# A change to a kernel

A Trainium2 kernel in raw Bass. Each change is traced through the code before it is run; then its result is given, and at the end why.

## The inputs

From the reference program:

~~~python
kernel_name = 'mk_decoder_preln_d1_seqx_r8_6e1b73'
~~~

The reference program's inputs, by name, type and shape:

~~~text
x: float32 [8, 128, 512]
ctx_4096: float32 [8, 128, 512]
itok_BxS2_0_2047: int32 [8, 128]
L0_attn_Wq_down: float32 [512, 64]
L0_attn_Wq_up: float32 [64, 512]
L0_attn_Wq_rope: float32 [512, 8192]
L0_attn_Wkv_down: float32 [512, 64]
L0_attn_Wk_up: float32 [64, 512]
L0_attn_Wv_up: float32 [64, 512]
L0_attn_Wk_rope: float32 [512, 64]
L0_attn_Wo: float32 [512, 512]
L0_xattn_Wq: float32 [512, 512]
L0_xattn_Wk: float32 [512, 128]
L0_xattn_Wv: float32 [512, 128]
L0_xattn_Wo: float32 [512, 512]
L0_ffn_gate_w: float32 [8, 512]
L0_ffn_base_w: float32 [512, 512]
L0_ffn_base_b: float32 [512]
L0_ffn_lora_A: float32 [8, 16, 512]
L0_ffn_lora_B: float32 [8, 512, 16]
~~~

## The kernel

This version passes the check below. Parts that the changes do not touch are left out, as marked.

~~~python
import math
from contextlib import ExitStack
import concourse.bass as bass
from concourse import mybir
F32 = mybir.dt.float32
F16 = mybir.dt.float16
I32 = mybir.dt.int32
ALU = mybir.AluOpType
ACT = mybir.ActivationFunctionType
AX = mybir.AxisListType
P = 128
B, S, DM = 8, 128, 512
TOK = B * S
KT = DM // P
HALF = TOK // 2
EPS = 1e-5
WS = 256.0
H, HD, RD, LAT = 128, 4, 64, 64
GH = 4
NG = H // GH
HT = H // KT
GW = GH * RD
CR = 3 * HD
CROW = RD
MROW = RD + GH * CR
MS = 16.0
ATT_SCALE = float(HD + RD) ** -0.5
VC = HD + 1
XH, NKV, XD_, THETA = 32, 8, 16, 10000.0
REP = XH // NKV
HF = XD_ // 2
XT_H = P // XD_
XS = float(XD_) ** -0.5
XVC = XD_ + 1
KW = NKV * XD_
NU = B * KT
TWO_PI = (6.28125, 0.0019340515136718750, 1.2556659146e-06)
MAGIC = 1.5 * 2 ** 23
E, R, SCALING = 8, 16, 2.0
AG = E * R + E
def build(nc, x, ctxT, pos, wdkr, wup, wvup, wqr, wo, xwq, xwkv, xwo, bw, ag, lb, bb, out):
    es = ExitStack()
    with es:
        def sem(name):
            return es.enter_context(nc.semaphore(name))
        top = [(nc.sbuf_base + 63) // 64 * 64]
        size = {F32: 4, F16: 2, I32: 4}
        def sb(name, shape, dt=F32):
            n = size[dt]
            for s in shape[1:]:
                n *= s
            at = top[0]
            top[0] = at + (n + 63) // 64 * 64
            return nc.alloc_sbuf_tensor_at(name, shape, dt, offset=at)
        xs = sb("xs", [P, B, DM])
        ident = sb("ident", [P, P])
# ... lines 57 to 63 left out
        krc = sb("krc", [P, B, NKV, XD_])
        xv = sb("xv", [P, B, NKV, XVC])
        xwo_sb = sb("xwo_sb", [P, KT, DM])
        bw_raw = sb("bw_raw", [P, KT, DM])
        ag_raw = sb("ag_raw", [P, KT, AG])
        posi = sb("posi", [P, B], I32)
        posf = sb("posf", [P, B])
        invf = sb("invf", [P, HF])
        ang = sb("ang", [P, B, HF])
        turns = sb("turns", [P, B, HF])
        red = sb("red", [P, 2, B, HF])
        sincos = sb("sincos", [P, 2, B, HF])
        cosq = sb("cosq", [P, B, HF])
        sinq = sb("sinq", [P, B, 2, HF])
        cosk = sb("cosk", [P, B, HF])
        sink = sb("sink", [P, B, 2, HF])
        mask = sb("mask", [P, XT_H])
        before = sb("before", [P, E, E])
        phase = top[0]
        XTh = sb("XTh", [P, KT, TOK], F16)
        XTl = sb("XTl", [P, KT, TOK], F16)
        Wraw = sb("Wraw", [P, 2, KT, GW])
        Wh = sb("Wh", [P, 2, KT, GW], F16)
        Wl = sb("Wl", [P, 2, KT, GW], F16)
        QC = sb("QC", [P, 2, 2, GH, HALF], F16)
        t2_at = top[0]
        QS = sb("QS", [P, 2, 2, GH, HALF], F16)
        KC = sb("KC", [P, 2, TOK], F16)
        KS = sb("KS", [P, TOK], F16)
        pr_at = top[0]
        PR = sb("PR", [P, B, GH * S])
        v_at = top[0]
        V = sb("V", [P, B, H, VC])
        Vg = sb("Vg", [P, 2, B, 32])
        os_at = top[0]
        OS = sb("OS", [P, 2, GH * S])
# ... lines 100 to 115 left out
        U = sb("U", [P, KT, TOK])
        SU = sb("SU", [P, KT, TOK])
# ... lines 118 to 125 left out
        ctx_raw = sb("ctx_raw", [P, KT, TOK])
        CTh = sb("CTh", [P, KT, TOK], F16)
        CTl = sb("CTl", [P, KT, TOK], F16)
        top[0] = phase
        lb_sb = sb("lb_sb", [P, DM])
        bias = sb("bias", [P, DM])
        Wxh = sb("Wxh", [P, KT, DM], F16)
        Wxl = sb("Wxl", [P, KT, DM], F16)
        bwh = sb("bwh", [P, KT, DM], F16)
        bwl = sb("bwl", [P, KT, DM], F16)
        agh = sb("agh", [P, KT, AG], F16)
        agl = sb("agl", [P, KT, AG], F16)
        kr = sb("kr", [P, B, NKV, REP, XD_])
        pn = sb("pn", [P, 3, 2, DM])
        Ah = sb("Ah", [P, 3, 2, KT, S], F16)
        Al = sb("Al", [P, 3, 2, KT, S], F16)
        rt = sb("rt", [P, 2, DM])
        qr = sb("qr", [P, 2, DM])
        KQ = sb("KQ", [P, 3, 2, P])
        KD = sb("KD", [P, 2, XT_H, S])
        xm = sb("xm", [P, 4, REP])
        XP = sb("XP", [P, 4, REP, S])
        XPT = sb("XPT", [P, 2, REP, S])
        rz = sb("rz", [P, XT_H])
        O2 = sb("O2", [P, 2, DM])
        O2T = sb("O2T", [P, 2, KT, S])
        lg = sb("lg", [P, E])
        ex = sb("ex", [P, E])
        mx = sb("mx", [P, 1])
        gt = sb("gt", [P, E, E])
        eq = sb("eq", [P, E, E])
        rank = sb("rank", [P, E])
        low = sb("low", [P, 2, E * R])
        lowT = sb("lowT", [P, 2, S])
        assert top[0] <= end1 - 4 * KT * TOK * 2
        PS = es.enter_context(nc.psum_tensor("PS", [P, 8, 512], F32))
        YD = nc.dram_tensor("q_content_parts", [H, CR, TOK], F16, kind="Internal").ap()
        XD = nc.dram_tensor("k_content_parts", [H, CR, TOK], F16, kind="Internal").ap()
        OD = nc.dram_tensor("head_outputs", [NG, GH * VC, GH, B, S], F32, kind="Internal").ap()
        s_x, s_wd, s_up, s_wo = sem("x_in"), sem("wd_in"), sem("up_in"), sem("wo_in")
        s_zero, s_fill, s_id = sem("zeroed"), sem("filled"), sem("ident_ready")
        s_con = sem("constants")
        s_dch, s_pch = sem("dve_chain"), sem("pool_chain")
        s_wds = sem("wd_split")
        s_c, s_ce, s_kl, s_kc = sem("c_ready"), sem("c_out"), sem("k_low"), sem("k_copied")
        s_u, s_uh, s_ul, s_uv = sem("up_ready"), sem("up_high"), sem("up_low"), sem("v_out")
        s_yx = sem("content_stored")
        s_w = [sem("w_in0"), sem("w_in1")]
        s_ws = sem("w_split")
# ... lines 175 to 185 left out
        s_wx, s_ctx, s_pos, s_ffn = sem("xw_in"), [sem(f"ctx_in{k}") for k in range(KT)], sem("pos_in"), sem("ffn_in")
        s_red, s_sc = sem("angles_ready"), sem("sincos_ready")
        s_kw, s_kvh, s_kvl = sem("kvw_in"), sem("ctx_high"), sem("ctx_low")
        s_kv, s_kvo, s_kvr, s_kx = sem("kv_ready"), sem("kv_out"), sem("k_roped"), sem("k_spread")
        s_xh, s_xl = sem("weights_high"), sem("weights_low")
        n_var = [sem(f"var_ready{n}") for n in range(3)]
        n_sd = [sem(f"rstd_ready{n}") for n in range(3)]
        n_xn = [sem(f"normed{n}") for n in range(3)]
        n_tp = [sem(f"normed_turned{n}") for n in range(3)]
        n_th = [sem(f"normed_high{n}") for n in range(3)]
        n_tl = [sem(f"normed_low{n}") for n in range(3)]
        s_xq, s_xqp, s_xqr = sem("xq_ready"), sem("xq_read"), sem("xq_roped")
        s_xt, s_kq, s_kd = sem("kq_turned"), sem("kq_out"), sem("kd_ready")
        s_s, s_xm, s_ex, s_pt, s_pe = sem("xs_ready"), sem("xmax_ready"), sem("xexp_ready"), sem("pT_ready"), sem("pT_out")
        s_xo, s_xon = sem("xo_ready"), sem("xo_out")
        s_ot, s_oT, s_o2, s_x2 = sem("oT_ready"), sem("oT_out"), sem("o2_ready"), sem("x2_ready")
        s_xb, s_lg, s_lge, s_ge = sem("bias_added"), sem("low_ready"), sem("logits_out"), sem("low_out")
        s_gx, s_gy = sem("gate_ready"), sem("gate_exp")
        s_lw, s_lt, s_lT, s_f, s_x3 = sem("low_weighted"), sem("lowT_ready"), sem("lowT_out"), sem("ffn_ready"), sem("x3_ready")
        bF = (6, 7)
        FIRST, LAST = -2 * KT, (B + 2) * KT
        bQ, bA, bB, bM, bO = (0, 1), (2, 3), (4, 5), 6, 7
        block = es.enter_context(nc.Block())
        def steps(eng, step, first, last, before, after):
            for g in before:
                step(g, g % 2)
            with eng.Fori(0, (last - first + 1) // 2) as i:
                step(2 * i + first, 1)
                step(2 * i + first + 1, 0)
            for g in after:
                step(g, g % 2)
        @block.sync
        def _(sp):
# ... lines 219 to 243 left out
            def contents(g, par):
                for j in range(GH):
                    r = CROW + CR * j
                    sp.dma_start(QC[r:r + CR, par, :, j, :], YD[bass.ds(g * GH + j, 1)].rearrange("h r k -> (h r) k")
                                 ).then_inc(s_y[par], 16)
                sp.dma_start(KC[CROW:MROW, par, :], XD[bass.ds(g * GH, GH)].rearrange("h r k -> (h r) k")
                             ).then_inc(s_y[par], 16)
            def q_again(g, par, t):
                sp.wait_ge(s_qh, 8 * g + 4 * (t + 1))
                sp.dma_start(QS[RD:P, par, t], QC[0:RD, par, t]).then_inc(s_qd[t], 16)
            def maxima(g, par, t):
                sp.wait_ge(s_me, 2 * g + t + 1)
                sp.dma_start(QC[MROW:MROW + 1, par, t], mT[:, t, :]).then_inc(s_md[t], 16)
            def outputs(g, t):
                sp.wait_ge(s_oe, 2 * g + t + 1)
                for b in range(4):
                    sp.dma_start(OD[bass.ds(g, 1), :, :, 4 * t + b, :].rearrange("a r j q -> (a r) j q"),
                                 OS[32 * b:32 * b + GH * VC, t, :]).then_inc(s_od[t], 16)
# ... lines 262 to 283 left out
            def gather(T):
                for t in range(2):
                    sp.wait_ge(s_od[t], 64 * (T + 1) * NG // KT)
                src = OD[T * NG // KT:(T + 1) * NG // KT].rearrange("g r j b q -> g r j (b q)")
                for j in range(GH):
                    rows = slice(j * P // GH, (j + 1) * P // GH)
                    sums = src[:, VC * j + HD:VC * (j + 1), j, :].to_broadcast([NG // KT, HD, TOK])
                    sp.dma_start(U[rows, T, :], src[:, VC * j:VC * j + HD, j, :]).then_inc(s_ud[T], 16)
                    sp.dma_start(SU[rows, T, :], sums).then_inc(s_ud[T], 16)
            steps(sp, step, 1, 24, [-1, 0], [])
# ... lines 294 to 300 left out
            sp.dma_start(lb_sb[:], lb).then_inc(s_ffn, 16)
            sp.dma_start(bias[:], bb.to_broadcast([P, DM])).then_inc(s_ffn, 16)
            for b in range(B):
                sp.wait_ge(s_x3, b + 1)
# ... lines 305 to 307 left out
        def _(pool):
            nc.gpsimd.memset(ident[:], 0.0).then_inc(s_pch, 1)
            pool.wait_ge(s_pch, 1)
            nc.gpsimd.affine_select(out=ident[:], in_=ident[:], compare_op=ALU.not_equal, fill=1.0,
                                    base=0, pattern=[[-1, P]], channel_multiplier=1).then_inc(s_id, 1)
            pool.wait_ge(s_id, 1)
            nc.gpsimd.memset(QC[RD:P], 0.0).then_inc(s_zero, 1)
            pool.wait_ge(s_zero, 1)
            nc.gpsimd.memset(KC[96:P], MS).then_inc(s_zero, 1)
            pool.wait_ge(s_zero, 2)
            nc.gpsimd.memset(Vg[:], 0.0).then_inc(s_zero, 1)
            nc.gpsimd.memset(power[:], -0.5)
            nc.gpsimd.memset(xv[:, :, :, XD_], 1.0)
            nc.gpsimd.memset(wscale[:], WS).then_inc(s_zero, 1)
            for i in range(HF):
                nc.gpsimd.memset(invf[:, i:i + 1], 1.0 / THETA ** (2 * i / XD_))
            nc.gpsimd.memset(before[:], 1.0)
            nc.gpsimd.memset(mask[:], 1.0).then_inc(s_con, 1)
            pool.wait_ge(s_con, 1)
            nc.gpsimd.affine_select(out=mask[:], in_=mask[:], compare_op=ALU.is_ge, fill=0.0, base=0,
                                    pattern=[[-XD_, XT_H]], channel_multiplier=1).then_inc(s_con, 1)
            nc.gpsimd.affine_select(out=before[:], in_=before[:], compare_op=ALU.is_gt, fill=0.0, base=0,
                                    pattern=[[1, E], [-1, E]], channel_multiplier=0).then_inc(s_con, 1)
            pool.wait_ge(s_con, 2)
            nc.gpsimd.affine_select(out=mask[:], in_=mask[:], compare_op=ALU.is_ge, fill=0.0, base=XD_ - 1,
                                    pattern=[[XD_, XT_H]], channel_multiplier=-1).then_inc(s_con, 1)
            pool.wait_ge(n_var[0], 1)
            nc.gpsimd.tensor_tensor(rstd[:, 0], rstd[:, 0], power[:].to_broadcast([P, B]), ALU.pow).then_inc(n_sd[0], 1)
            pool.wait_ge(s_kv, B)
            pool.wait_ge(s_kvr, B)
            nc.gpsimd.memset(V[:, :, :, HD], 1.0).then_inc(s_zero, 1)
            def split(g, par):
                if not isinstance(g, int) or g >= 2:
                    pool.wait_ge(s_q, 4 * (g - 1))
                pool.wait_ge(s_w[par], 8 * (g - par) + 16)
                scale = wscale[:].to_broadcast([P, KT, GW])
                nc.gpsimd.tensor_tensor(Wh[:, par], Wraw[:, par], scale, ALU.mult).then_inc(s_pch, 1)
                pool.wait_ge(s_pch, 2 * g + 2)
                nc.gpsimd.tensor_tensor(Wraw[:, par], Wraw[:, par], scale, ALU.mult).then_inc(s_pch, 1)
                pool.wait_ge(s_pch, 2 * g + 3)
                nc.gpsimd.tensor_tensor(Wl[:, par], Wraw[:, par], Wh[:, par], ALU.subtract).then_inc(s_ws, 1)
            def values(g, par):
                if not isinstance(g, int) or g >= 2:
                    pool.wait_ge(s_pv, 2 * (g - 1))
                nc.gpsimd.tensor_copy(
                    Vg[:, par, :, 0:GH * VC],
                    V[:].rearrange("p b h c -> p b (h c)")[:, :, bass.ds(g * (GH * VC), GH * VC)]).then_inc(s_vg, 1)
            pool.wait_ge(s_zero, 5)
            split(0, 0)
            split(1, 1)
            pool.wait_ge(s_ce, 4)
            for i in range(2):
                nc.gpsimd.tensor_copy(KC[0:RD, i, :], KS[0:RD, :]).then_inc(s_kc, 1)
            pool.wait_ge(s_uv, B)
            values(0, 0)
            def step(g, par):
                if not isinstance(g, int) or g + 2 < NG:
                    split(g + 2, par)
                if not isinstance(g, int) or g + 1 < NG:
                    values(g + 1, 1 - par)
            steps(pool, step, 1, 28, [0], [29, 30])
            pool.wait_ge(s_pv, 2 * NG)
            nc.gpsimd.tensor_copy(kr[:].rearrange("p b h r d -> p (b h) r d"),
                                  krc[:].rearrange("p b h d -> p (b h) d")[:, :, None, :].to_broadcast([P, B * NKV, REP, XD_])
                                  ).then_inc(s_kx, 1)
            def inverse(n, b):
                if 0 <= b < B:
                    pool.wait_ge(n_var[n], b + 1)
                    nc.gpsimd.tensor_tensor(rstd[:, n, b:b + 1], rstd[:, n, b:b + 1], power[:], ALU.pow).then_inc(n_sd[n], 1)
            inverse(1, 0)
            pool.wait_ge(s_ffn, 80)
            for u in range(FIRST, LAST):
                b, r = u // KT, u % KT
                if 0 <= u + 2 < NU:
                    v = u + 2
                    pool.wait_ge(s_kq, v + 1)
                    if v >= 2:
                        pool.wait_ge(s_s, 2 * (v - 1))
                    nc.gpsimd.tensor_tensor(KD[:, v % 2], KQ[:, v % 3, 0, None, :].to_broadcast([P, XT_H, S]),
                                            mask[:, :, None].to_broadcast([P, XT_H, S]), ALU.mult).then_inc(s_kd, 1)
                if r == 0 and 0 <= b + 1 < B:
                    v = b + 1
                    pool.wait_ge(s_xqp, v + 1)
                    if v >= 2:
                        pool.wait_ge(s_xt, KT * (v - 1))
                    nc.gpsimd.tensor_tensor(qr[:, v % 2], rt[:, 0], rt[:, 1], ALU.add).then_inc(s_xqr, 1)
                if r == 0 and 0 <= b - 2 < B:
                    v = b - 2
                    pool.wait_ge(n_xn[2], v + 1)
                    nc.gpsimd.tensor_tensor(xs[:, v, :], xs[:, v, :], bias[:], ALU.add).then_inc(s_xb, 1)
                if r == 3:
                    inverse(2, b - 1)
                    inverse(1, b + 3)
        @block.scalar
        def _(act):
            act.wait_ge(s_kw, 16)
            nc.scalar.activation(kvw_h[:], kvw_raw[:], ACT.Copy, scale=WS).then_inc(s_kvh, 1)
            for k in range(KT):
                act.wait_ge(s_ctx[k], 16)
                nc.scalar.activation(CTh[:, k], ctx_raw[:, k], ACT.Copy).then_inc(s_kvh, 1)
            act.wait_ge(s_red, 1)
            nc.scalar.activation(sincos[:].rearrange("p a b f -> p (a b f)"), red[:].rearrange("p a b f -> p (a b f)"),
                                 ACT.Sin).then_inc(s_sc, 1)
            act.wait_ge(s_zero, 4)
            for b in range(B):
                act.wait_ge(s_kv, b + 1)
                kv = PS[:, 4 + b % 2, :].rearrange("p (a h d) -> p a h d", h=NKV, d=XD_)
                nc.scalar.activation(krc[:, b], kv[:, 0], ACT.Copy, scale=1 / WS)
                nc.scalar.activation(xv[:, b, :, 0:XD_], kv[:, 1], ACT.Copy, scale=1 / WS).then_inc(s_kvo, 1)
            for b in range(B):
                act.wait_ge(n_tp[0], b + 1)
                nc.scalar.activation(XTh[:, :, b * S:(b + 1) * S],
                                     PS[:, b % 2, :].rearrange("p (k s) -> p k s", k=KT), ACT.Copy).then_inc(n_th[0], 1)
            act.wait_ge(s_c, 4)
            for t in range(2):
                sl = slice(t * HALF, (t + 1) * HALF)
                nc.scalar.activation(cT[:, sl], PS[:, 2 + t, :], ACT.Copy, scale=1 / WS).then_inc(s_ce, 1)
                nc.scalar.activation(KS[0:RD, sl], PS[0:RD, 4 + t, :], ACT.Copy, scale=1 / WS).then_inc(s_ce, 1)
            for u in range(16):
                act.wait_ge(s_u, u + 1)
                w, T, t = u // 8, u // 2 % 4, u % 2
                nc.scalar.activation(stg[:, 2 * w, T, t * HALF:(t + 1) * HALF], PS[:, (6, 7, 0, 1)[u % 4], :],
                                     ACT.Copy).then_inc(s_uh, 1)
            act.wait_ge(s_zero, 5)
            for b in range(B):
                act.wait_ge(s_u, 17 + b)
                nc.scalar.activation(V[:, b, :, 0:HD], PS[:, (6, 7, 0, 1)[b % 4], :].rearrange("p (h d) -> p h d", d=HD),
                                     ACT.Copy).then_inc(s_uv, 1)
            def q_high(g, par, c):
                t, p = c // 2, c % 2
                act.wait_ge(s_q, 4 * g + c + 1)
                for h in range(2):
                    nc.scalar.activation(QC[0:RD, par, t, 2 * p + h, :],
                                         PS[RD * h:RD * (h + 1), bQ[c % 2], :], ACT.Copy, scale=1 / WS).then_inc(s_qh, 1)
            def exps(g, b):
                act.wait_ge(s_b, 8 * g + b + 1)
                if not isinstance(g, int) or g >= 1:
                    act.wait_ge(s_pv, 2 * g - 1 + b // 4)
                nc.scalar.activation(PR[:, b, :], PS[:, bB[b % 2], :], ACT.Exp, scale=ATT_SCALE).then_inc(s_e, 1)
            def o_out(g, t):
                act.wait_ge(s_pv, 2 * g + t + 1)
                if not isinstance(g, int) or g >= 1:
                    act.wait_ge(s_od[t], 64 * g)
                nc.scalar.activation(OS[:, t, :], PS[:, bO, :], ACT.Copy).then_inc(s_oe, 1)
            def step(g, par):
                cur, nxt = not isinstance(g, int) or g >= 0, not isinstance(g, int) or g + 1 < NG
# ... lines 454 to 480 left out
            for h, w in ((Wxh, wx_raw), (bwh, bw_raw), (agh, ag_raw)):
                nc.scalar.activation(h[:], w[:], ACT.Copy, scale=WS).then_inc(s_xh, 1)
            def norm_high(n, b, bank, used):
                if 0 <= b < B:
                    act.wait_ge(n_tp[n], b + 1)
                    if b >= 2:
                        act.wait_ge(used, b - 1)
                    nc.scalar.activation(Ah[:, n, b % 2], PS[:, bank, :].rearrange("p (k s) -> p k s", k=KT),
                                         ACT.Copy).then_inc(n_th[n], 1)
            def exp_half(n):
                act.wait_ge(s_xm, n + 1)
                if n >= 4:
                    act.wait_ge(s_pt, n - 3)
                for j in range(REP):
                    last = nc.scalar.activation(XP[:, n % 4, j], PS[:, 2 + n % 3, j * S:(j + 1) * S], ACT.Exp,
                                                bias=xm[:, n % 4, j:j + 1])
                last.then_inc(s_ex, 1)
            for u in range(FIRST, LAST):
                b, r = u // KT, u % KT
                if 0 <= u + 2 < NU:
                    v = u + 2
                    act.wait_ge(s_xt, v + 1)
                    if v >= 3:
                        act.wait_ge(s_kd, v - 2)
                        act.wait_ge(s_s, 2 * (v - 2))
                    nc.scalar.activation(KQ[:, v % 3].rearrange("p a s -> p (a s)"), PS[:, 0, 0:2 * S], ACT.Copy).then_inc(s_kq, 1)
                if r == 1 and 0 <= b - 1 < B:
                    v = b - 1
                    act.wait_ge(s_ot, v + 1)
                    if v >= 2:
                        act.wait_ge(s_o2, v - 1)
                    nc.scalar.activation(O2T[:, v % 2], PS[:, bF[0], :].rearrange("p (k s) -> p k s", k=KT), ACT.Copy
                                         ).then_inc(s_oT, 1)
                if r == 2 and 0 <= b - 2 < B:
                    act.wait_ge(s_gx, b - 1)
                    nc.scalar.activation(ex[:], ex[:], ACT.Exp).then_inc(s_gy, 1)
                if r == 3 and 0 <= b - 2 < B:
                    v = b - 2
                    act.wait_ge(s_lt, v + 1)
                    if v >= 2:
                        act.wait_ge(s_f, v - 1)
                    nc.scalar.activation(lowT[:, v % 2], PS[:, bF[0], 0:S], ACT.Copy, scale=WS).then_inc(s_lT, 1)
                if 0 <= u + 1 < NU:
                    exp_half(2 * u + 2)
# ... lines 525 to 527 left out
                if r == 1:
                    if 0 <= b - 2 < B:
                        v = b - 2
                        act.wait_ge(s_lge, v + 1)
                        if v >= 2:
                            act.wait_ge(s_lt, v - 1)
                        nc.scalar.activation(low[:, v % 2, :], PS[:, bF[1], 0:E * R], ACT.Copy, scale=1 / WS).then_inc(s_ge, 1)
                    norm_high(1, b + 2, bF[0], s_xq)
        @block.vector
        def _(dve):
            chain = [0]
            def link(ins):
                chain[0] += 1
                ins.then_inc(s_dch, 1)
                dve.wait_ge(s_dch, chain[0])
            dve.wait_ge(s_pos, 16)
            dve.wait_ge(s_con, 4)
            link(nc.vector.tensor_copy(posf[:], posi[:]))
            link(nc.vector.tensor_tensor(ang[:], posf[:, :, None].to_broadcast([P, B, HF]),
                                         invf[:, None, :].to_broadcast([P, B, HF]), ALU.mult))
            for i, quarter in enumerate((0.0, 0.25)):
                r = red[:, i]
                link(nc.vector.tensor_scalar(turns[:], ang[:], 1 / (2 * math.pi), quarter, ALU.mult, ALU.add))
                link(nc.vector.tensor_scalar(turns[:], turns[:], MAGIC, None, ALU.add))
                link(nc.vector.tensor_scalar(turns[:], turns[:], MAGIC, None, ALU.subtract))
                src = ang[:]
                for part in TWO_PI:
                    link(nc.vector.scalar_tensor_tensor(r, turns[:], -part, src, ALU.mult, ALU.add))
                    src = r
# ... lines 557 to 561 left out
            dve.wait_ge(s_kvh, 1)
            nc.vector.scalar_tensor_tensor(kvw_l[:], kvw_raw[:], WS, kvw_h[:], ALU.mult, ALU.subtract).then_inc(s_kvl, 1)
            for k in range(KT):
                dve.wait_ge(s_kvh, k + 2)
                nc.vector.tensor_tensor(CTl[:, k], ctx_raw[:, k], CTh[:, k], ALU.subtract).then_inc(s_kvl, 1)
            dve.wait_ge(s_x, 16 * B)
            for b in range(B):
# ... lines 569 to 572 left out
            link(last)
            nc.vector.tensor_scalar(rstd[:, 0], mv[:, 0, :, 1], EPS, None, ALU.add).then_inc(n_var[0], 1)
            dve.wait_ge(n_sd[0], 1)
            for b in range(B):
                nc.vector.tensor_scalar(xn[:, b, :], xs[:, b, :], mv[:, 0, b, 0:1], rstd[:, 0, b:b + 1],
                                        ALU.subtract, ALU.mult).then_inc(n_xn[0], 1)
            dve.wait_ge(s_sc, 1)
            for co, si, f in ((cosq, sinq, XS / WS), (cosk, sink, 1.0)):
# ... lines 581 to 586 left out
            link(nc.vector.tensor_copy(wd_h[:], wd_raw[:]))
            nc.vector.tensor_tensor(wd_l[:], wd_raw[:], wd_h[:], ALU.subtract).then_inc(s_wds, 1)
            for b in range(B):
                dve.wait_ge(n_th[0], b + 1)
                sl = slice(b * S, (b + 1) * S)
                nc.vector.tensor_tensor(XTl[:, :, sl], PS[:, b % 2, :].rearrange("p (k s) -> p k s", k=KT),
                                        XTh[:, :, sl], ALU.subtract).then_inc(n_tl[0], 1)
            def rope(q, t, nh, b, co, si):
                q = q.rearrange("p (h a f) -> p h a f", a=2, f=HF)
                t = [t[:, i, :].rearrange("p (h a f) -> p h a f", a=2, f=HF) for i in range(2)]
                nc.vector.tensor_tensor(t[0], q, co[:, b, None, None, :].to_broadcast([P, nh, 2, HF]), ALU.mult)
                nc.vector.tensor_tensor(t[1][:, :, 0, :], q[:, :, 1, :], si[:, b, 0, None, :].to_broadcast([P, nh, HF]), ALU.mult)
                return nc.vector.tensor_tensor(t[1][:, :, 1, :], q[:, :, 0, :], si[:, b, 1, None, :].to_broadcast([P, nh, HF]), ALU.mult)
            for t in range(2):
                sl = slice(t * HALF, (t + 1) * HALF)
                dve.wait_ge(s_ce, 2 * t + 2)
                nc.vector.scalar_tensor_tensor(KS[RD:P, sl], PS[0:RD, 4 + t, :], 1 / WS, KS[0:RD, sl],
                                               ALU.mult, ALU.subtract).then_inc(s_kl, 1)
            for u in range(16):
                dve.wait_ge(s_uh, u + 1)
                w, T, t = u // 8, u // 2 % 4, u % 2
                sl = slice(t * HALF, (t + 1) * HALF)
                nc.vector.tensor_tensor(stg[:, 2 * w + 1, T, sl], PS[:, (6, 7, 0, 1)[u % 4], :],
                                        stg[:, 2 * w, T, sl], ALU.subtract).then_inc(s_ul, 1)
                if u % 2:
                    b = u // 2
                    dve.wait_ge(s_kvo, b + 1)
                    k = krc[:, b].rearrange("p h d -> p (h d)")
                    link(rope(k, krt, NKV, b, cosk, sink))
                    nc.vector.tensor_tensor(k, krt[:, 0], krt[:, 1], ALU.add).then_inc(s_kvr, 1)
                    dve.wait_ge(s_kvr, b + 1)
            def q_low(g, par, c):
                t, p = c // 2, c % 2
                for h in range(2):
                    dve.wait_ge(s_qh, 8 * g + 2 * c + h + 1)
                    j = 2 * p + h
                    nc.vector.scalar_tensor_tensor(QS[0:RD, par, t, j, :], PS[RD * h:RD * (h + 1), bQ[c % 2], :], 1 / WS,
                                                   QC[0:RD, par, t, j, :], ALU.mult, ALU.subtract).then_inc(s_ql, 1)
            def row_max(g, par, b):
                dve.wait_ge(s_a, 8 * g + b + 1)
                nc.vector.tensor_reduce(mneg[:, par, b // 4, :, b % 4],
                                        PS[:, bA[b % 2], :].rearrange("p (j k) -> p j k", j=GH),
                                        AX.X, ALU.max, negate=True).then_inc(s_m, 1)
            def max_out(g, t):
                dve.wait_ge(s_mt, 2 * g + t + 1)
                if not isinstance(g, int) or g >= 1:
                    dve.wait_ge(s_md[t], 16 * g)
                nc.vector.tensor_scalar(mT[:, t, :], PS[0:16, bM, 0:S], 1 / MS, None, ALU.mult).then_inc(s_me, 1)
# ... lines 635 to 653 left out
            def normalise(T, t):
                sl = slice(t * HALF, (t + 1) * HALF)
                dve.wait_ge(s_ud[T], 32 * GH)
                link(nc.vector.reciprocal(SU[:, T, sl], SU[:, T, sl]))
                nc.vector.tensor_tensor(U[:, T, sl], U[:, T, sl], SU[:, T, sl], ALU.mult).then_inc(s_un, 1)
# ... lines 659 to 668 left out
            def norm_stats(n, b):
                if 0 <= b < B:
                    link(nc.vector.bn_stats(stats[:, n, :], xs[:, b, :]))
                    link(nc.vector.bn_aggr(mv[:, n, b, :], stats[:, n, :]))
                    nc.vector.tensor_scalar(rstd[:, n, b:b + 1], mv[:, n, b, 1:2], EPS, None, ALU.add).then_inc(n_var[n], 1)
            def norm_rows(n, b):
                if 0 <= b < B:
                    dve.wait_ge(n_sd[n], b + 1)
                    if b >= 2:
                        dve.wait_ge(n_tp[n], b - 1)
                    nc.vector.tensor_scalar(pn[:, n, b % 2], xs[:, b, :], mv[:, n, b, 0:1], rstd[:, n, b:b + 1],
                                            ALU.subtract, ALU.mult).then_inc(n_xn[n], 1)
            def norm_low(n, b, bank):
                if 0 <= b < B:
                    dve.wait_ge(n_th[n], b + 1)
                    nc.vector.tensor_tensor(Al[:, n, b % 2], PS[:, bank, :].rearrange("p (k s) -> p k s", k=KT),
                                            Ah[:, n, b % 2], ALU.subtract).then_inc(n_tl[n], 1)
            def x_max(n):
                dve.wait_ge(s_s, n + 1)
                if n >= 4:
                    dve.wait_ge(s_ex, n - 3)
                nc.vector.tensor_reduce(xm[:, n % 4], PS[:, 2 + n % 3, :].rearrange("p (j k) -> p j k", j=REP),
                                        AX.X, ALU.max, negate=True).then_inc(s_xm, 1)
            def p_turned(n):
                dve.wait_ge(s_pt, n + 1)
                if n >= 2:
                    dve.wait_ge(s_xo, n - 1)
                nc.vector.tensor_copy(XPT[:, n % 2].rearrange("p j q -> p (j q)"), PS[:, 5, :]).then_inc(s_pe, 1)
            def x_outputs(u):
                b, t = u // KT, u % KT
                dve.wait_ge(s_xo, 2 * u + 2)
                if t == 0 and b >= 2:
                    dve.wait_ge(s_ot, b - 1)
                o = PS[:, 1, 0:XT_H * XVC].rearrange("p (h c) -> p h c", c=XVC)
                link(nc.vector.reciprocal(rz[:], o[:, :, XD_]))
                nc.vector.tensor_tensor(O2[:, b % 2, t * P:(t + 1) * P].rearrange("p (h d) -> p h d", d=XD_), o[:, :, 0:XD_],
                                        rz[:, :, None].to_broadcast([P, XT_H, XD_]), ALU.mult).then_inc(s_xon, 1)
                dve.wait_ge(s_xon, u + 1)
            def gate_first(b):
                dve.wait_ge(s_lg, b + 1)
                nc.vector.tensor_scalar(lg[:], PS[:, bF[1], E * R:AG], 1 / WS, None, ALU.mult).then_inc(s_lge, 1)
                dve.wait_ge(s_lge, b + 1)
                link(nc.vector.tensor_reduce(mx[:], lg[:], AX.X, ALU.max))
                nc.vector.tensor_scalar(ex[:], lg[:], mx[:], None, ALU.subtract).then_inc(s_gx, 1)
                one, other = lg[:, :, None].to_broadcast([P, E, E]), lg[:, None, :].to_broadcast([P, E, E])
                nc.vector.tensor_tensor(gt[:], other, one, ALU.is_gt)
                link(nc.vector.tensor_tensor(eq[:], other, one, ALU.is_equal))
                link(nc.vector.tensor_tensor(eq[:], eq[:], before[:], ALU.mult))
                link(nc.vector.tensor_tensor(gt[:], gt[:], eq[:], ALU.add))
                link(nc.vector.tensor_reduce(rank[:], gt[:], AX.X, ALU.add))
            def gate_last(b):
                dve.wait_ge(s_gy, b + 1)
                link(nc.vector.scalar_tensor_tensor(ex[:], rank[:], 1.5, ex[:], ALU.is_lt, ALU.mult))
                link(nc.vector.tensor_reduce(mx[:], ex[:], AX.X, ALU.add))
                link(nc.vector.reciprocal(mx[:], mx[:]))
                link(nc.vector.tensor_scalar(ex[:], ex[:], mx[:], SCALING, ALU.mult, ALU.mult))
                dve.wait_ge(s_ge, b + 1)
                l = low[:, b % 2, :].rearrange("p (e r) -> p e r", r=R)
                nc.vector.tensor_tensor(l, l, ex[:, :, None].to_broadcast([P, E, R]), ALU.mult).then_inc(s_lw, 1)
                dve.wait_ge(s_lw, b + 1)
            for b in range(B):
                dve.wait_ge(s_o1, b + 1)
                nc.vector.tensor_tensor(xs[:, b, :], xs[:, b, :], PS[:, (b + 6) % 8, :], ALU.add).then_inc(s_x1, 1)
                if b == 0:
                    dve.wait_ge(s_x1, 1)
                    norm_stats(1, 0)
            dve.wait_ge(s_x1, B)
            for u in range(FIRST, LAST):
# ... lines 737 to 739 left out
                if r == 0:
                    if 0 <= b - 3 < B:
                        v = b - 3
                        dve.wait_ge(s_f, v + 1)
                        dve.wait_ge(s_xb, v + 1)
                        nc.vector.scalar_tensor_tensor(xs[:, v, :], PS[:, bF[1], :], 1 / WS, xs[:, v, :],
                                                       ALU.mult, ALU.add).then_inc(s_x3, 1)
                    norm_rows(2, b - 2)
                    norm_rows(1, b + 2)
                    if 0 <= b + 1 < B:
                        v = b + 1
                        dve.wait_ge(s_xq, v + 1)
                        if v >= 1:
                            dve.wait_ge(s_xqr, v)
                        rope(PS[:, bF[0], :], rt, XH, v, cosq, sinq).then_inc(s_xqp, 1)
                for h in range(2):
                    if 0 <= u < NU:
                        p_turned(2 * u + h)
                    if 0 <= u + 1 < NU:
                        x_max(2 * u + 2 + h)
                if r == 0:
                    norm_low(2, b - 2, bF[1])
                if r == 1:
                    if 0 <= b - 2 < B:
                        gate_first(b - 2)
                    norm_low(1, b + 2, bF[0])
                if r == 2:
                    if 0 <= b - 2 < B:
                        gate_last(b - 2)
                    if 0 <= b - 1 < B:
                        v = b - 1
                        dve.wait_ge(s_o2, v + 1)
                        nc.vector.tensor_tensor(xs[:, v, :], xs[:, v, :], PS[:, bF[1], :], ALU.add).then_inc(s_x2, 1)
                        dve.wait_ge(s_x2, v + 1)
                if r == 3:
# ... lines 775 to 779 left out
            nc.vector.scalar_tensor_tensor(xs[:, v, :], PS[:, bF[1], :], 1 / WS, xs[:, v, :],
                                           ALU.mult, ALU.add).then_inc(s_x3, 1)
        @block.tensor
        def _(pe):
            mm = nc.tensor.matmul
            def parts(bank, xh, xl, wh, wl, c0, c1, start=True, stop=True):
                for k in range(KT):
                    for n, (xt, wt) in enumerate([(xh, wh), (xh, wl), (xl, wh)]):
                        last = mm(PS[:, bank, 0:c1 - c0], xt[:, k], wt[:, k, c0:c1],
                                  start=(start and k == 0 and n == 0), stop=(stop and k == KT - 1 and n == 2))
                return last
# ... lines 791 to 817 left out
            for u in range(24):
# ... lines 819 to 823 left out
                if u < 16:
                    w, T, t = u // 8, u // 2 % 4, u % 2
                    r = LAT * w
                    mm(PS[:, bank, :], up[r:r + LAT, T * P:(T + 1) * P], cT[r:r + LAT, t * HALF:(t + 1) * HALF],
                       start=True, stop=True).then_inc(s_u, 1)
                else:
                    b = u - 16
# ... lines 831 to 848 left out
            def rough_scores(g, par, b):
                if b == 0:
                    pe.wait_ge(s_y[par], (g - par) * 40 + 80)
                if b % 4 == 0:
                    pe.wait_ge(s_qh, 8 * g + b + 4)
                if not isinstance(g, int) or g >= 1 or b >= 2:
                    pe.wait_ge(s_m, 8 * g + b - 1)
                for j in range(GH):
                    last = mm(PS[:, bA[b % 2], j * S:(j + 1) * S], QC[0:MROW, par, b // 4, j, b % 4 * S:(b % 4 + 1) * S],
                              KC[0:MROW, par, b * S:(b + 1) * S], start=True, stop=True)
                last.then_inc(s_a, 1)
            def max_turn(g, par, t):
                pe.wait_ge(s_m, 8 * g + 4 * t + 4)
                if not isinstance(g, int) or g >= 1 or t >= 1:
                    pe.wait_ge(s_me, 2 * g + t)
                nc.tensor.transpose(PS[0:16, bM, 0:S], mneg[:, par, t].rearrange("p j b -> p (j b)"), ident[:]).then_inc(s_mt, 1)
            def scores(g, par, b):
                t = b // 4
                if b % 4 == 0:
                    pe.wait_ge(s_md[t], 16 * (g + 1))
                    pe.wait_ge(s_qd[t], 16 * (g + 1))
                    pe.wait_ge(s_ql, 8 * g + 4 * t + 4)
                if not isinstance(g, int) or g >= 1 or b >= 2:
                    pe.wait_ge(s_e, 8 * g + b - 1)
                mm(PS[:, bB[b % 2], :].rearrange("p (j q) -> p j q", j=GH), KC[0:MROW + 1, par, b * S:(b + 1) * S],
                   QC[0:MROW + 1, par, t, :, b % 4 * S:(b % 4 + 1) * S], start=True, stop=False)
                mm(PS[:, bB[b % 2], :].rearrange("p (j q) -> p j q", j=GH), KS[:, b * S:(b + 1) * S],
                   QS[:, par, t, :, b % 4 * S:(b % 4 + 1) * S], start=False, stop=True).then_inc(s_b, 1)
            def weigh(g, par, t):
                pe.wait_ge(s_e, 8 * g + 4 * t + 4)
                if t == 0:
                    pe.wait_ge(s_vg, g + 1)
                if not isinstance(g, int) or g >= 1 or t >= 1:
                    pe.wait_ge(s_oe, 2 * g + t)
                for b in range(4):
                    last = mm(PS[32 * b:32 * (b + 1), bO, :], Vg[:, par, 4 * t + b, :], PR[:, 4 * t + b, :],
                              start=True, stop=True)
                last.then_inc(s_pv, 1)
# ... lines 887 to 920 left out
            for b in range(B):
                if b % 4 == 0:
                    pe.wait_ge(s_un, 2 * (KT - 1) + b // 4 + 1)
                mm(PS[:, (b + 6) % 8, :], U[:, KT - 1, b * S:(b + 1) * S], wo_sb[:, KT - 1, :],
                   start=False, stop=True).then_inc(s_o1, 1)
            pe.wait_ge(s_x1, B)
            pe.wait_ge(s_kx, 1)
            pe.wait_ge(s_xl, 3)
            pe.wait_ge(s_ffn, 80)
            last_read = {}
            def take(bank, sem, value):
                if bank in last_read:
                    pe.wait_ge(*last_read[bank])
                last_read[bank] = (sem, value)
            def turn(u):
                b, t = u // KT, u % KT
                if u >= 1:
                    pe.wait_ge(s_kq, u)
                if t == 0:
                    pe.wait_ge(s_xqr, b + 1)
                keys = kr[:, b, 2 * t:2 * t + 2].rearrange("p h r d -> p (h r d)")
                nc.tensor.transpose(PS[:, 0, 0:P], keys, ident[:])
                nc.tensor.transpose(PS[:, 0, P:2 * P], qr[:, b % 2, t * P:(t + 1) * P], ident[:]).then_inc(s_xt, 1)
            def x_scores(n):
                u = n // 2
                pe.wait_ge(s_kd, u + 1)
                if n >= 3:
                    pe.wait_ge(s_ex, n - 2)
                mm(PS[:, 2 + n % 3, :], KQ[:, u % 3, 1], KD[:, u % 2, REP * (n % 2):REP * (n % 2 + 1), :],
                   start=True, stop=True).then_inc(s_s, 1)
            def turn_probs(n):
                pe.wait_ge(s_ex, n + 1)
                if n >= 1:
                    pe.wait_ge(s_pe, n)
                for j in range(REP):
                    last = nc.tensor.transpose(PS[:, 5, j * S:(j + 1) * S], XP[:, n % 4, j], ident[:])
                last.then_inc(s_pt, 1)
            def x_weigh(u):
                b, t = u // KT, u % KT
                if u >= 1:
                    pe.wait_ge(s_xon, u)
                for h in range(2):
                    pe.wait_ge(s_pe, 2 * u + h + 1)
                    for j in range(REP):
                        c = (h * REP + j) * XVC
                        last = mm(PS[:, 1, c:c + XVC], XPT[:, h, j], xv[:, b, 2 * t + h, :], start=True, stop=True)
                    last.then_inc(s_xo, 1)
            def norm_turn(n, b, bank):
                if 0 <= b < B:
                    pe.wait_ge(n_xn[n], b + 1)
                    take(bank, n_tl[n], b + 1)
                    for k in range(KT):
                        last = nc.tensor.transpose(PS[:, bank, k * S:(k + 1) * S], pn[:, n, b % 2, k * P:(k + 1) * P], ident[:])
                    last.then_inc(n_tp[n], 1)
            for u in range(FIRST, LAST):
                b, r = u // KT, u % KT
                if 0 <= u + 2 < NU:
                    turn(u + 2)
                if 0 <= u - 1 < NU:
                    x_weigh(u - 1)
                if r == 0 and 0 <= b + 1 < B:
                    v = b + 1
                    pe.wait_ge(n_tl[1], v + 1)
                    take(bF[0], s_xqp, v + 1)
                    parts(bF[0], Ah[:, 1, v % 2], Al[:, 1, v % 2], Wxh, Wxl, 0, DM).then_inc(s_xq, 1)
                if r == 1 and 0 <= b - 1 < B:
                    v = b - 1
# ... lines 988 to 999 left out
                if r == 3 and 0 <= b - 2 < B:
                    v = b - 2
                    pe.wait_ge(s_lw, v + 1)
                    take(bF[0], s_lT, v + 1)
                    nc.tensor.transpose(PS[:, bF[0], 0:S], low[:, v % 2, :], ident[:]).then_inc(s_lt, 1)
                    take(bF[1], s_x3, v + 1)
                    parts(bF[1], Ah[:, 2, v % 2], Al[:, 2, v % 2], bwh, bwl, 0, DM, stop=False)
# ... lines 1007 to 1020 left out
                if r == 3 and 0 <= b - 2 < B:
                    v = b - 2
                    pe.wait_ge(s_lT, v + 1)
                    mm(PS[:, bF[1], :], lowT[:, v % 2], lb_sb[:], start=False, stop=True).then_inc(s_f, 1)
def kernel(**inputs):
    import numpy as np
# ... lines 1027 to 1048 left out
    args = [nc.dram_tensor("in_" + k, v.shape, mybir.dt.from_np(v.dtype), kind="ExternalInput").ap() for k, v in arrays.items()]
    out = nc.dram_tensor("y", (B, S, DM), F32, kind="ExternalOutput").ap()
# ... lines 1051 to 1054 left out
~~~

## The check

Each version is built for the chip and then run in the instruction-level simulator with its race detector on. The run must end, and the outputs must be finite and agree with the reference within bounds. A version can fail by a data race, a semaphore race, a deadlock, NaN or inf, wrong values, a read of memory that it has not written, or a refusal by the build. The simulator fills memory that was never written with NaN and refuses most reads of bytes that still belong to an earlier tile. The race detector takes semaphore waits and drains, with what follows from them, as order. Queue order serves between TensorE's matmuls and transposes, except in the row-tile case below; on another engine it does not order a compute instruction's write after an earlier compute instruction's read, whatever the distance. It also counts as data races, when nothing orders them, two engines on one PSUM bank and 32-partition quadrant, reads included; two matmuls from different row tiles of one tiling mode into one bank and quadrant; and two Pool instructions in which different Q7 cores both read or both write the same 16 partitions, the cores being counted from each operand's start partition. A wait on an engine's compute instruction covers its earlier compute instructions. Most reads of SBUF or PSUM bytes last written under another tensor's name are refused, padding included.

## Change 1, to the kernel above

~~~diff
--- before.py
+++ after.py
@@ -33,6 +33,9 @@
 XS = float(XD_) ** -0.5
 XVC = XD_ + 1
 KW = NKV * XD_
+XROW = P // 2
+X3 = 3 * XD_
+UQ, UC = XT_H // 2, XT_H // 2 + XT_H // REP
 NU = B * KT
 TWO_PI = (6.28125, 0.0019340515136718750, 1.2556659146e-06)
 MAGIC = 1.5 * 2 ** 23
@@ -77,7 +80,6 @@
         sinq = sb("sinq", [P, B, 2, HF])
         cosk = sb("cosk", [P, B, HF])
         sink = sb("sink", [P, B, 2, HF])
-        mask = sb("mask", [P, XT_H])
         before = sb("before", [P, E, E])
         phase = top[0]
         XTh = sb("XTh", [P, KT, TOK], F16)
@@ -135,14 +137,15 @@
         bwl = sb("bwl", [P, KT, DM], F16)
         agh = sb("agh", [P, KT, AG], F16)
         agl = sb("agl", [P, KT, AG], F16)
-        kr = sb("kr", [P, B, NKV, REP, XD_])
+        id16 = sb("id16", [P, P], F16)
+        kst = sb("kst", [P, 2, NKV, 2, XROW], F16)
+        qst = sb("qst", [P, 2, XH, XROW], F16)
         pn = sb("pn", [P, 3, 2, DM])
         Ah = sb("Ah", [P, 3, 2, KT, S], F16)
         Al = sb("Al", [P, 3, 2, KT, S], F16)
         rt = sb("rt", [P, 2, DM])
-        qr = sb("qr", [P, 2, DM])
-        KQ = sb("KQ", [P, 3, 2, P])
-        KD = sb("KD", [P, 2, XT_H, S])
+        qr = sb("qr", [P, DM])
+        KQ = sb("KQ", [P, 2, UC, S], F16)
         xm = sb("xm", [P, 4, REP])
         XP = sb("XP", [P, 4, REP, S])
         XPT = sb("XPT", [P, 2, REP, S])
@@ -159,6 +162,7 @@
         lowT = sb("lowT", [P, 2, S])
         assert top[0] <= end1 - 4 * KT * TOK * 2
         PS = es.enter_context(nc.psum_tensor("PS", [P, 8, 512], F32))
+        PT16 = PS[:, 0, :].bitcast(F16)
         YD = nc.dram_tensor("q_content_parts", [H, CR, TOK], F16, kind="Internal").ap()
         XD = nc.dram_tensor("k_content_parts", [H, CR, TOK], F16, kind="Internal").ap()
         OD = nc.dram_tensor("head_outputs", [NG, GH * VC, GH, B, S], F32, kind="Internal").ap()
@@ -195,7 +199,8 @@
         n_th = [sem(f"normed_high{n}") for n in range(3)]
         n_tl = [sem(f"normed_low{n}") for n in range(3)]
         s_xq, s_xqp, s_xqr = sem("xq_ready"), sem("xq_read"), sem("xq_roped")
-        s_xt, s_kq, s_kd = sem("kq_turned"), sem("kq_out"), sem("kd_ready")
+        s_xqa, s_qst, s_kst = sem("xq_added"), sem("xq_high"), sem("xk_parts")
+        s_xt, s_kq = sem("kq_turned"), sem("kq_out")
         s_s, s_xm, s_ex, s_pt, s_pe = sem("xs_ready"), sem("xmax_ready"), sem("xexp_ready"), sem("pT_ready"), sem("pT_out")
         s_xo, s_xon = sem("xo_ready"), sem("xo_out")
         s_ot, s_oT, s_o2, s_x2 = sem("oT_ready"), sem("oT_out"), sem("o2_ready"), sem("x2_ready")
@@ -321,16 +326,10 @@
             nc.gpsimd.memset(wscale[:], WS).then_inc(s_zero, 1)
             for i in range(HF):
                 nc.gpsimd.memset(invf[:, i:i + 1], 1.0 / THETA ** (2 * i / XD_))
-            nc.gpsimd.memset(before[:], 1.0)
-            nc.gpsimd.memset(mask[:], 1.0).then_inc(s_con, 1)
+            nc.gpsimd.memset(before[:], 1.0).then_inc(s_con, 1)
             pool.wait_ge(s_con, 1)
-            nc.gpsimd.affine_select(out=mask[:], in_=mask[:], compare_op=ALU.is_ge, fill=0.0, base=0,
-                                    pattern=[[-XD_, XT_H]], channel_multiplier=1).then_inc(s_con, 1)
             nc.gpsimd.affine_select(out=before[:], in_=before[:], compare_op=ALU.is_gt, fill=0.0, base=0,
                                     pattern=[[1, E], [-1, E]], channel_multiplier=0).then_inc(s_con, 1)
-            pool.wait_ge(s_con, 2)
-            nc.gpsimd.affine_select(out=mask[:], in_=mask[:], compare_op=ALU.is_ge, fill=0.0, base=XD_ - 1,
-                                    pattern=[[XD_, XT_H]], channel_multiplier=-1).then_inc(s_con, 1)
             pool.wait_ge(n_var[0], 1)
             nc.gpsimd.tensor_tensor(rstd[:, 0], rstd[:, 0], power[:].to_broadcast([P, B]), ALU.pow).then_inc(n_sd[0], 1)
             pool.wait_ge(s_kv, B)
@@ -367,9 +366,10 @@
                     values(g + 1, 1 - par)
             steps(pool, step, 1, 28, [0], [29, 30])
             pool.wait_ge(s_pv, 2 * NG)
-            nc.gpsimd.tensor_copy(kr[:].rearrange("p b h r d -> p (b h) r d"),
-                                  krc[:].rearrange("p b h d -> p (b h) d")[:, :, None, :].to_broadcast([P, B * NKV, REP, XD_])
-                                  ).then_inc(s_kx, 1)
+            nc.gpsimd.tensor_copy(id16[:], ident[:])
+            nc.gpsimd.memset(kst[:], 0.0)
+            nc.gpsimd.memset(qst[:], 0.0).then_inc(s_kx, 1)
+            pool.wait_ge(s_kx, 1)
             def inverse(n, b):
                 if 0 <= b < B:
                     pool.wait_ge(n_var[n], b + 1)
@@ -378,19 +378,27 @@
             pool.wait_ge(s_ffn, 80)
             for u in range(FIRST, LAST):
                 b, r = u // KT, u % KT
-                if 0 <= u + 2 < NU:
-                    v = u + 2
-                    pool.wait_ge(s_kq, v + 1)
-                    if v >= 2:
-                        pool.wait_ge(s_s, 2 * (v - 1))
-                    nc.gpsimd.tensor_tensor(KD[:, v % 2], KQ[:, v % 3, 0, None, :].to_broadcast([P, XT_H, S]),
-                                            mask[:, :, None].to_broadcast([P, XT_H, S]), ALU.mult).then_inc(s_kd, 1)
                 if r == 0 and 0 <= b + 1 < B:
                     v = b + 1
-                    pool.wait_ge(s_xqp, v + 1)
                     if v >= 2:
                         pool.wait_ge(s_xt, KT * (v - 1))
-                    nc.gpsimd.tensor_tensor(qr[:, v % 2], rt[:, 0], rt[:, 1], ALU.add).then_inc(s_xqr, 1)
+                    k = krc[:, v, :, None, :].to_broadcast([P, NKV, 2, XD_])
+                    part = [kst[:, v % 2, :, :, XD_ * i:XD_ * (i + 1)] for i in range(3)]
+                    nc.gpsimd.tensor_copy(part[0], k).then_inc(s_kst, 1)
+                    nc.gpsimd.tensor_copy(part[2], k)
+                    pool.wait_ge(s_kst, 2 * v + 1)
+                    nc.gpsimd.tensor_tensor(part[1], k, part[0], ALU.subtract).then_inc(s_kst, 1)
+                    pool.wait_ge(s_xqp, v + 1)
+                    q = qr[:].rearrange("p (h d) -> p h d", d=XD_)
+                    part = [qst[:, v % 2, :, XD_ * i:XD_ * (i + 1)] for i in range(3)]
+                    nc.gpsimd.tensor_tensor(qr[:], rt[:, 0], rt[:, 1], ALU.add).then_inc(s_xqa, 1)
+                    pool.wait_ge(s_xqa, v + 1)
+                    nc.gpsimd.tensor_copy(part[0], q).then_inc(s_qst, 1)
+                    nc.gpsimd.tensor_copy(part[1], q)
+                    pool.wait_ge(s_qst, v + 1)
+                    nc.gpsimd.tensor_tensor(part[2], q, part[0], ALU.subtract).then_inc(s_xqr, 1)
+                    if v + 1 < B:
+                        pool.wait_ge(s_xqr, v + 1)
                 if r == 0 and 0 <= b - 2 < B:
                     v = b - 2
                     pool.wait_ge(n_xn[2], v + 1)
@@ -500,10 +508,9 @@
                 if 0 <= u + 2 < NU:
                     v = u + 2
                     act.wait_ge(s_xt, v + 1)
-                    if v >= 3:
-                        act.wait_ge(s_kd, v - 2)
-                        act.wait_ge(s_s, 2 * (v - 2))
-                    nc.scalar.activation(KQ[:, v % 3].rearrange("p a s -> p (a s)"), PS[:, 0, 0:2 * S], ACT.Copy).then_inc(s_kq, 1)
+                    if v >= 2:
+                        act.wait_ge(s_s, 2 * (v - 1))
+                    nc.scalar.activation(KQ[:, v % 2].rearrange("p c s -> p (c s)"), PT16[:, 0:UC * S], ACT.Copy).then_inc(s_kq, 1)
                 if r == 1 and 0 <= b - 1 < B:
                     v = b - 1
                     act.wait_ge(s_ot, v + 1)
@@ -541,7 +548,7 @@
                 ins.then_inc(s_dch, 1)
                 dve.wait_ge(s_dch, chain[0])
             dve.wait_ge(s_pos, 16)
-            dve.wait_ge(s_con, 4)
+            dve.wait_ge(s_con, 2)
             link(nc.vector.tensor_copy(posf[:], posi[:]))
             link(nc.vector.tensor_tensor(ang[:], posf[:, :, None].to_broadcast([P, B, HF]),
                                          invf[:, None, :].to_broadcast([P, B, HF]), ALU.mult))
@@ -750,7 +757,7 @@
                         v = b + 1
                         dve.wait_ge(s_xq, v + 1)
                         if v >= 1:
-                            dve.wait_ge(s_xqr, v)
+                            dve.wait_ge(s_xqa, v)
                         rope(PS[:, bF[0], :], rt, XH, v, cosq, sinq).then_inc(s_xqp, 1)
                 for h in range(2):
                     if 0 <= u < NU:
@@ -938,16 +945,23 @@
                     pe.wait_ge(s_kq, u)
                 if t == 0:
                     pe.wait_ge(s_xqr, b + 1)
-                keys = kr[:, b, 2 * t:2 * t + 2].rearrange("p h r d -> p (h r d)")
-                nc.tensor.transpose(PS[:, 0, 0:P], keys, ident[:])
-                nc.tensor.transpose(PS[:, 0, P:2 * P], qr[:, b % 2, t * P:(t + 1) * P], ident[:]).then_inc(s_xt, 1)
+                q = qst[:, b % 2].rearrange("p h r -> p (h r)")
+                k = kst[:, b % 2].rearrange("p h a r -> p (h a r)")
+                for c in range(UC):
+                    src = q[:, (t * UQ + c) * P:(t * UQ + c + 1) * P] if c < UQ else \
+                        k[:, (t * (UC - UQ) + c - UQ) * P:(t * (UC - UQ) + c - UQ + 1) * P]
+                    last = nc.tensor.transpose(PT16[:, c * S:(c + 1) * S], src, id16[:])
+                last.then_inc(s_xt, 1)
             def x_scores(n):
                 u = n // 2
-                pe.wait_ge(s_kd, u + 1)
+                pe.wait_ge(s_kq, u + 1)
                 if n >= 3:
                     pe.wait_ge(s_ex, n - 2)
-                mm(PS[:, 2 + n % 3, :], KQ[:, u % 3, 1], KD[:, u % 2, REP * (n % 2):REP * (n % 2 + 1), :],
-                   start=True, stop=True).then_inc(s_s, 1)
+                r = XROW * (n % 2)
+                for j in range(REP):
+                    last = mm(PS[:, 2 + n % 3, j * S:(j + 1) * S], KQ[r:r + X3, u % 2, j], KQ[r:r + X3, u % 2, UQ + 2 * j // REP],
+                              start=True, stop=True)
+                last.then_inc(s_s, 1)
             def turn_probs(n):
                 pe.wait_ge(s_ex, n + 1)
                 if n >= 1:
@@ -962,8 +976,8 @@
                 for h in range(2):
                     pe.wait_ge(s_pe, 2 * u + h + 1)
                     for j in range(REP):
-                        c = (h * REP + j) * XVC
-                        last = mm(PS[:, 1, c:c + XVC], XPT[:, h, j], xv[:, b, 2 * t + h, :], start=True, stop=True)
+                        c = (2 * j + h) * XVC
+                        last = mm(PS[:, 1, c:c + XVC], XPT[:, h, j], xv[:, b, 2 * t + 2 * j // REP, :], start=True, stop=True)
                     last.then_inc(s_xo, 1)
             def norm_turn(n, b, bank):
                 if 0 <= b < B:
~~~

### Trace

1. Hunks in order.
- Constants: `XROW`=64, `X3`=48, `UQ`=4, `UC`=4+2=6.
- `mask` removed; `phase` moves down 64 bytes.
- `kr`, `KD` removed. New fp16 `id16` [P,128], `kst` [P,2,8,2,64], `qst` [P,2,32,64]; `qr` single; `KQ` fp16 [P,2,6,128].
- `PT16`: fp16 view of bank 0, 1024 elements.
- Semaphores `s_xqa`, `s_qst`, `s_kst` added, `s_kd` removed.
- Pool constants: `s_con` now ends at 2.
- Pool: `id16` copy, two memsets, `s_kx`.
- Pool loop: hi/lo split into `kst`, `qst`.
- ScalarE: copy `PT16[:, 0:768]` to `KQ[:, v % 2]`.
- VectorE: `s_con` 2; rope waits on `s_xqa`.
- TensorE `turn`: six fp16 transposes; `x_scores`: four matmuls on rows 0..47 or 64..111; `x_weigh`: new column and value head.

2. Space. Removed per partition: `kr` 16384, `KD` 8192, half of `qr` 2048, old `KQ` 3072 = 29696 bytes. Added: 256 + 4096 + 8192 + 3072 = 15616. The phase shrinks, so the printed assert keeps holding.

3. `s_con`. Increments: `memset(before)` gives 1, `pool.wait_ge(s_con, 1)`, `affine_select(before)` gives 2. `dve.wait_ge(s_con, 2)` is met only by the second, and that wait covers the earlier `invf` memsets. The dropped `pool.wait_ge(s_con, 2)` guarded only `mask`.

4. Aliasing. `top[0] = phase` puts the new tensors over first-phase bytes. Offsets from `phase`: `lb_sb`, `bias` to 4096; `Wxh`..`bwl` to 20480; `agh`, `agl` to 22656; `id16` to 22912; `kst` to 27008; `qst` to 35200; `pn` to 47488. First phase: `XTh`, `XTl` 0..16384, `Wraw` to 24576, `Wh` to 28672, `Wl` to 32768, `QC` to 49152. Are these free at `pool.wait_ge(s_pv, 2 * NG)`? The last `weigh` follows all exps and scores, which waited on `s_md`, `s_qd`, `s_ql` and `s_y`; the Q matmuls reading `Wh`, `Wl` precede it on TensorE. Pool's own `split` writes reach `s_pv` through `s_ws`, by lines partly left out. The old `kr` write covered 22656..39040 behind the same wait, so the new range is a subset. `pn`, `Ah`, `rt` and later tensors move down into `QC`, `QS`, `KC`, `KS`, `PR`, `V`; their writers come after `s_o1`/`s_x1`, beyond the last `weigh`.

5. First writes. `id16`, `kst`, `qst` are written whole under their own names before `s_kx` reaches 1, so padding columns 48..63 that the transposes read hold zeros. `pool.wait_ge(s_kx, 1)` orders the memsets before the loop's writes; `pe.wait_ge(s_kx, 1)` covers `id16`. All operands start at partition 0, so each Q7 core keeps its own 16 partitions. None of the Pool operands is in PSUM.

6. Pool key split, v=0 (u=-4), v=3, v=7. `part[0]` copy makes `s_kst` 2v+1: 1, 7, 15. The wait `2 * v + 1` precedes the subtract, which makes 2v+2. Can the wait be met by another increment? Before trip v's copy, both increments of trip v-1 must be complete: its subtract is earlier than the `s_xqr` instruction, and `pool.wait_ge(s_xqr, v + 1)` ends the trip, so the count is exactly 2v. Slot reuse: v=2 writes slot 0 after `s_xt >= 4`, all four `turn` units of b=0; v=7 waits 24, covering b=5. `krc` is final: `pool.wait_ge(s_kvr, B)` came earlier.

7. Pool query split. Add into `qr` after `s_xqp >= v+1`, then `s_xqa >= v+1`, two copies, `s_qst >= v+1`, subtract to `s_xqr`. Does trip v+1 overwrite single `qr` under trip v's reads? `pool.wait_ge(s_xqr, v + 1)` for v=0..6 covers both copies and the subtract; v=7 has no successor. VectorE's rope for v rewrites `rt` after `s_xqa >= v`, the add that is now the only reader of `rt`. `pe.wait_ge(s_xqr, b + 1)` covers the `kst` writes too, being earlier Pool instructions.

8. Bank 0. Six 128-column transposes fill elements 0..767, bytes 0..1535 of 2048. The Trainium skill, "PSUM — Partial Sum Buffer", says a 2-byte transpose writes pairs as words and lands correctly with unit step, even runs and 4-byte starts; starts are c·256 bytes. Input, identity and output are all fp16. ScalarE reads only the written 768 elements after `s_xt >= v+1`; `turn(u)` rewrites after `s_kq >= u`. Earlier fp32 use of bank 0 is closed by `pe.wait_ge(s_x1, B)`. `PT16` views the same tensor `PS`.

9. `KQ` slots. Writer v=2 (slot 0) waits `s_s >= 2`, i.e. `x_scores(0)` and `(1)`; v=31 waits 60, covering n=58, 59 of u=29. Readers wait `s_kq >= u+1`.

10. Row tiles. Even n uses rows 0..47, odd n rows 64..111: different row tiles. Banks `2 + n % 3`: n=0→2, 1→3, 2→4, 3→2. So n and n+3 share a bank from opposite row tiles, where queue order does not count. `pe.wait_ge(s_ex, n - 2)` for n=3 needs `exp_half(0)`, which waited `s_xm >= 1`, which waited `s_s >= 1`: matmul 0 complete. For n=63: `s_ex >= 61`, exp of n=60. Neighbours n, n+1, n+2 lie in different banks; the four matmuls of one n share a row tile. n=0..2 follow the `s_x1` wait. Both operands start at partition r, 0 or 64.

11. Heads. Chunk c<4 of unit t holds heads 8t+2c (rows 0..63) and 8t+2c+1 (rows 64..127). `x_scores` (h, j) uses local head 2j+h, whose key head is 2t+(2j+h)//4 = 2t+j//2. `2 * j // REP` gives 0,0,1,1; chunk 4+that is `k[:, (2t+..)*128]`, one key head duplicated over a=0,1. `x_weigh` writes column (2j+h)·17, largest 119..135, with `xv` head 2t+j//2. `x_outputs` reads heads in order 0..7. Rows: q (hi, hi, lo) against k (hi, lo, hi) give qh·kh + qh·kl + ql·kh. Output is [q, k], as before. The scale `XS / WS` is already in `cosq`, so fp16 magnitudes are moderate; q's low part may be subnormal, an absolute error near 6e-8.

12. Deadlock. Removed with `s_kd`: Pool's waits on `s_kq`, `s_s` and ScalarE's on `s_kd`. Pool's `s_xt >= 4(v-1)` at u=4(v-1) needs turns up to 4v-5, issued by TensorE at u=4v-7 and depending on `s_xqr` v-1 only. ScalarE at trip u waits `s_s >= 2u+2`, below the `2u+3` that `exp_half(2u)`'s successor already needs, and `exp_half(2u+1)` of the previous trip implied it. The calls of `x_scores` are in left-out lines; their position is not printed.

13. Weighing. No printed line gives a race, an unwritten read or a wrong index. The riskiest new access is the cross-row-tile write of `x_scores(n)` into the bank of n-3, closed by `pe.wait_ge(s_ex, n - 2)`; next is the rewrite of `qr`, closed by `pool.wait_ge(s_xqr, v + 1)`. Residual risk lies in the fp16 view of bank 0 and in moved aliases. The forecast is a pass.

Verdict before the run: it passes the check (chance of passing: 77 in 100).

### Result

The version passed the check.

## Why change 1 passed

A near version failed with a data race:

~~~text
PsumBankConflict: PSUM bank conflict (core 0): PE WRITE(PS) and the earlier PE WRITE(PS) both use PSUM bank 2, partitions 0-31, and nothing orders them: the earlier instruction is PE instruction #3657 and engine PE is only synchronized with PE instructions through #3650. PSUM collision: two Tensor Engine matmuls from different row tiles (stationary operands at SBUF partitions 0 and 64, tiling mode 64x128) write the same PSUM bank quadrant (partitions 0-127 and 0-127) without ordering. The PE array runs different row tiles of one tiling mode concurrently; on trn2 this is NRT error 1004 (PSUM_COLLISION) at 4 or more fp32 columns per matmul and silently wrong sums at 1-2 columns.
[cut]
~~~

From that version to this one:

~~~diff
--- before.py
+++ after.py
@@ -958,7 +958,7 @@
                 if n >= 3:
                     pe.wait_ge(s_ex, n - 2)
+                r = XROW * (n % 2)
                 for j in range(REP):
-                    h, r = n % 2 * REP + j, XROW * (j % 2)
-                    last = mm(PS[:, 2 + n % 3, j * S:(j + 1) * S], KQ[r:r + X3, u % 2, h // 2], KQ[r:r + X3, u % 2, UQ + h // REP],
+                    last = mm(PS[:, 2 + n % 3, j * S:(j + 1) * S], KQ[r:r + X3, u % 2, j], KQ[r:r + X3, u % 2, UQ + 2 * j // REP],
                               start=True, stop=True)
                 last.then_inc(s_s, 1)
@@ -977,6 +977,6 @@
                     pe.wait_ge(s_pe, 2 * u + h + 1)
                     for j in range(REP):
-                        c = (h * REP + j) * XVC
-                        last = mm(PS[:, 1, c:c + XVC], XPT[:, h, j], xv[:, b, 2 * t + h, :], start=True, stop=True)
+                        c = (2 * j + h) * XVC
+                        last = mm(PS[:, 1, c:c + XVC], XPT[:, h, j], xv[:, b, 2 * t + 2 * j // REP, :], start=True, stop=True)
                     last.then_inc(s_xo, 1)
             def norm_turn(n, b, bank):
~~~

The easiest place to break was `x_scores`, whose stationary operands `KQ[r:r + X3, ...]` start at partition 0 or 64, two row tiles. The Trainium skill, "PSUM — Partial Sum Buffer", states the rule: different row tiles cannot use one PSUM bank at once, and software must order them. The message agrees.

In the near version `r = XROW * (j % 2)` alternated inside the `j` loop, so the four matmuls of one n wrote bank `2 + n % 3` from partitions 0, 64, 0, 64 with no wait between them. The message names bank 2 and stationary partitions 0 and 64; #3657 is likely the j=0 matmul of such a group and the later writer its j=1 neighbour, which is not named.

Here `r = XROW * (n % 2)` stands outside the loop, so one n uses one row tile. Neighbouring n go to other banks. n and n-3 share a bank from opposite tiles, and `pe.wait_ge(s_ex, n - 2)` orders them through `s_xm` and `s_s`. The group now holds local heads 2j+h, so `x_weigh` uses column `(2 * j + h) * XVC` and value head `2 * t + 2 * j // REP`. The chip was not run.

The trace in hindsight. The forecast was right. Step 10 decided it: "the four matmuls of one n share a row tile", and `s_ex >= n - 2` orders n after n-3.

Step 12 is loose in three places. "Below the `2u+3`": `exp_half(2 * u + 2)` is what needs `s_s >= 2u+3`; the half right after `exp_half(2u)`, n=2u+1, needs only `2u+2`. "`exp_half(2u+1)` of the previous trip": the count 2u+2 is right, but its call is not printed, so that part rests on left-out lines. "Depending on `s_xqr` v-1 only" is false: `turn` also waits with `pe.wait_ge(s_kq, u)`, so those turns depend on ScalarE's copies too.

Step 4 rested on left-out lines for `split` and for the moved tensors' order; step 12 for the position of `x_scores`. The pass settles, for the simulator, the fp16 view of bank 0, the moved aliases and deadlock.

To carry over. When matmuls take stationary operands from different start partitions (0 and 64), list the PSUM bank and row tile of each matmul, within one loop and across bank reuse. Any two from different row tiles of one tiling mode into one bank and quadrant need a wait or an explicit drain, since queue order does not serve.
